# A change to a kernel

A Trainium2 kernel in Tile. Each change is traced through the code before it is run; then its result is given, and at the end why.

## The inputs

From the reference program:

~~~python
kernel_name = 'mk_gnn_resnorm_d4_gnn_r32_a3ec62'
~~~

The reference program's inputs, by name, type and shape:

~~~text
x: float32 [3125, 128]
src: int32 [100000]
dst: int32 [100000]
edge_attr_3: float32 [100000, 3]
edge_type_500: int32 [100000]
edge_type_8: int32 [100000]
node_type_4: int32 [3125]
L0_gnn_z: float32 [500, 64]
L0_gnn_Wc_w: float32 [192, 128]
L0_gnn_P_w: float32 [320, 128]
L0_gnn_y_w: float32 [128, 8]
L0_gnn_residual_weight: float32 [1]
L1_gnn_W1: float32 [128, 128]
L1_gnn_b1: float32 [128]
L1_gnn_W2: float32 [128, 128]
L1_gnn_b2: float32 [128]
L2_gnn_Wq: float32 [128, 128]
L2_gnn_Wk: float32 [128, 128]
L2_gnn_Wv: float32 [128, 128]
L2_gnn_We: float32 [3, 4]
L2_gnn_Wo: float32 [128, 128]
L2_gnn_bo: float32 [128]
L2_gnn_Wm: float32 [256, 128]
L2_gnn_bm: float32 [128]
L3_gnn_W_Q: float32 [4, 128, 128]
L3_gnn_W_K: float32 [4, 128, 128]
L3_gnn_W_V: float32 [4, 128, 128]
L3_gnn_W_edge: float32 [8, 128, 128]
L3_gnn_mu: float32 [8]
~~~

## The kernel

This version passes the check below. Parts that the changes do not touch are left out, as marked.

~~~python
from contextlib import ExitStack
import concourse.bass as bass
import concourse.tile as tile
from concourse import mybir
from concourse.masks import make_identity
from concourse._compat import with_exitstack
F32 = mybir.dt.float32
F16 = mybir.dt.float16
BF16 = mybir.dt.bfloat16
I32 = mybir.dt.int32
AF = mybir.ActivationFunctionType
OP = mybir.AluOpType
# ... lines 13 to 15 left out
P = 128
# ... lines 17 to 31 left out
R = 64
HC = 2 * D + H
NK = (PADREL + 1) // P
# ... lines 35 to 61 left out
def tile_gnn(ctx, tc, a, out):
    nc = tc.nc
    V, A, G, T = nc.vector, nc.scalar, nc.gpsimd, nc.tensor
    const = ctx.enter_context(tc.tile_pool(name="const", bufs=1))
# ... lines 66 to 68 left out
    slots = early.enter_context(tc.tile_pool(name="slots", bufs=1))
# ... lines 70 to 82 left out
    identb = const.tile([P, P], BF16, name="identb")
    V.tensor_copy(identb, ident)
# ... lines 85 to 93 left out
    before = const.tile([P, SUP * P], BF16, name="before")
# ... lines 95 to 119 left out
    class Keys:
# ... lines 121 to 157 left out
        def place(self, nm, base0, kw, ps, put):
            base = base0
            posi = kw.tile([P, EC], I32, name="posi", bufs=1)
            for c0 in range(0, EC, SUP):
# ... lines 162 to 176 left out
                for j in range(SUP):
                    T.transpose(ohT_ps[:, j, :], oh[:, j, :], identb)
# ... lines 179 to 198 left out
    def edge_table(key, unsorted, payload, between):
        table = dram.tile([E + ETAIL, PW], I32, name="edge_table")
        keep = const.tile([P, NT, 4], F32, name="order_sb_d")
        with tc.tile_pool(name="key_d", bufs=1) as kp, tc.tile_pool(name="kw_d", bufs=3) as kw, \
                tc.tile_pool(name="kps_d", bufs=1, space=PSUM) as ps:
# ... lines 204 to 300 left out
    zq = slots.tile([P, NK, 4 * R], BF16, name="zq")
    G.memset(zq[:, :, 3 * R:], 0.0)
    def tables(tp, ps):
# ... lines 304 to 338 left out
        table(a["L0_gnn_z"], NREL, R, zw[:R], z_tab, zq)
        table(a["x"], N, D, w0[:, D:D + HC], h_tab)
    with tc.tile_pool(name="edges", bufs=1) as ep:
# ... lines 342 to 377 left out
        with tc.tile_pool(name="fallp", bufs=1, space=PSUM) as ps:
# ... lines 379 to 382 left out
        with tc.tile_pool(name="tab", bufs=3) as tp:
# ... lines 384 to 386 left out
            self.node = late.tile([P, NT], I32, name=f"node_{nm}")
            V.tensor_copy(self.node, rec[:, :, 0])
            self.start = late.tile([P, NT], F32, name=f"start_{nm}")
            V.tensor_copy(self.start, rec[:, :, 1])
            self.deg = late.tile([P, NT], F32, name=f"deg_{nm}")
            V.tensor_copy(self.deg, rec[:, :, 2])
            self.type = late.tile([P, NT], F32, name=f"type_{nm}")
            V.tensor_copy(self.type, rec[:, :, 3])
            deg1 = late.tile([P, NT], F32, name=f"deg1_{nm}")
            V.tensor_scalar(deg1, self.deg, 1.0, None, op0=OP.max)
            self.rdeg = late.tile([P, NT], F32, name=f"rdeg_{nm}")
            V.reciprocal(self.rdeg, deg1)
        def ids(self, t):
            return self.node[:, t:t + 1]
    od = Order("d", order_d)
    over = late.tile([P, NT], F32, name="over")
    for t in range(NT):
        V.tensor_scalar(over[:, t:t + 1], od.deg[:, t:t + 1], float(W - 1 - CAP[t]), 0.0, op0=OP.add, op1=OP.max)
    most = late.tile([P, 1], F32, name="most")
    V.tensor_reduce(most, over, AX.X, OP.max)
    rounds = late.tile([1, 1], I32, name="rounds")
    with tc.tile_pool(name="overp", bufs=1, space=PSUM) as ps:
        most_ps = ps.tile([P, P], F32, name="most_ps")
        T.transpose(most_ps, most.to_broadcast([P, P]), ident)
        rounds0 = late.tile([1, 1], I32, name="rounds0")
        V.tensor_reduce(rounds0, most_ps[0:1, :], AX.X, OP.max)
        V.tensor_scalar(rounds, rounds0, 3, None, op0=OP.arith_shift_right)
    mask = late.tile([P, NS], F32, name="mask")
    rel = slots.tile([P, NS], I32, name="rel")
    srcx = late.tile([P, NS], I32, name="srcx")
    srclo = slots.tile([P, NS], F32, name="srclo")
    srchi = slots.tile([P, NS], BF16, name="srchi")
    pay_tab = dram.tile([P, NS * PW], I32, name="pay_tab")
    rel_tab = dram.tile([-(-NS // P) * P, P], F16, name="rel_tab")
    with tc.tile_pool(name="srcp", bufs=1) as sp, tc.tile_pool(name="srcq", bufs=2, space=PSUM) as ps:
        pay_sb = sp.tile([P, NS, PW], I32, name="pay_sb")
        start_i = sp.tile([P, NT], I32, name="start_i")
        V.tensor_copy(start_i, od.start)
        for t in range(NT):
            gather(pay_sb[:, OFF[t]:OFF[t + 1], :].rearrange("p s w -> p (s w)"), edge_tab, start_i[:, t:t + 1])
        nc.sync.dma_start(pay_tab, pay_sb.rearrange("p s w -> p (s w)"))
        srcs = sp.tile([P, NS], I32, name="srcs")
        for t in range(NT):
            sl = slice(OFF[t], OFF[t + 1])
            V.tensor_copy(srcx[:, sl], pay_sb[:, sl, 0])
            live = sp.tile([P, max(CAP)], F32, name="live", bufs=2)
            V.tensor_scalar(live[:, :CAP[t]], slotid[:, :CAP[t]], od.deg[:, t:t + 1], None, op0=OP.is_lt)
            V.tensor_scalar(mask[:, sl], live[:, :CAP[t]], -NEG, NEG, op0=OP.mult, op1=OP.add)
            V.scalar_tensor_tensor(rel[:, sl], pay_sb[:, sl, 1], float(-PADREL), live[:, :CAP[t]],
                                   op0=OP.add, op1=OP.mult)
            V.scalar_tensor_tensor(srcs[:, sl], pay_sb[:, sl, 0], float(-NP), live[:, :CAP[t]],
                                   op0=OP.add, op1=OP.mult)
        V.tensor_scalar(rel, rel, float(PADREL), None, op0=OP.add)
        V.tensor_scalar(srcs, srcs, float(NP), None, op0=OP.add)
        digit = sp.tile([P, NS], I32, name="digit")
        V.tensor_scalar(digit, srcs, 127, None, op0=OP.bitwise_and)
        V.tensor_scalar(srclo, digit, 1.0, None, op0=OP.add)
        V.tensor_scalar(digit, srcs, 7, None, op0=OP.arith_shift_right)
        V.tensor_copy(srchi, digit)
        relf = sp.tile([P, NS], F32, name="relf")
        V.tensor_copy(relf, rel)
        for o in range(0, NS, P):
            n = min(P, NS - o)
            rps = ps.tile([P, P], F32, name="rps")
            T.transpose(rps[:n], relf[:, o:o + n], ident)
            r16 = sp.tile([P, P], F16, name="r16", bufs=2)
            A.activation(r16[:n], rps[:n], AF.Copy)
            nc.sync.dma_start(rel_tab[o:o + n], r16[:n])
    c_tab = dram.tile([NCW * P, NT * CW], BF16, name="c_tab")
    c_at = c_tab.rearrange("(c p) (t w) -> t p c w", p=P, w=CW)
    outdeg = late.tile([P, NT], F32, name="outdeg")
    V.memset(outdeg, 0.0)
    crowd = late.tile([P, NT], F32, name="crowd")
    V.memset(crowd, 0.0)
    blk0 = {}
    for nb in sorted(set(NB)):
        blk0[nb] = late.tile([P, NT], F32, name=f"blk0_{nb}")
        G.iota(blk0[nb], pattern=[[nb * P, NT]], base=0, channel_multiplier=0, allow_small_or_imprecise_dtypes=True)
    SG = 8
    SE = max(NB) * CW // P
# ... lines 467 to 475 stand in the diff
        rf = pool.tile([P, 1], F32, name="c_rf")
        V.tensor_copy(rf, ri)
        for k in range(2):
# ... lines 479 to 485 stand in the diff
                V.tensor_tensor(to[:, i // 2:i // 2 + k, :, :w], nums[:, i:i + k * w]
                                .rearrange("p (b w) -> p b w", w=w).unsqueeze(2).to_broadcast([P, k, P, w]),
                                up[:, :, :w].unsqueeze(1).to_broadcast([P, k, P, w]), op=OP.is_equal)
    def counts(t, cp, ps, up):
        n, nb = CAP[t], NB[t]
        NA = NT * nb
        sl = slice(OFF[t], OFF[t + 1])
        oh = cp.tile([P, NT * max(CAP)], BF16, name="c_oh")[:, :NT * n]
        oh3 = oh.rearrange("p (j s) -> p j s", s=n)
        V.tensor_tensor(oh3, srchi[:, sl].unsqueeze(1).to_broadcast([P, NT, n]),
                        each_j[:, :, :n], op=OP.is_equal)
        inc = cp.tile([P, NT * max(CAP)], F32, name="c_inc")[:, :NT * n]
        inc3 = inc.rearrange("p (j s) -> p j s", s=n)
        V.tensor_tensor_scan(inc, oh, oh, 0.0, op0=OP.add, op1=OP.max)
        yield
        end = cp.tile([P, NT + 1], F32, name="c_end")
        V.memset(end[:, 0:1], 0.0)
        V.tensor_copy(end[:, 1:], inc3[:, :, n - 1])
        cnt = cp.tile([P, NT], BF16, name="c_cnt")
        V.tensor_sub(cnt, end[:, 1:], end[:, :NT])
        pre = ps.tile([P, 2, NT], F32, name="c_pre", tag="c_ps")
        T.matmul(pre[:, 0, :], upperb, cnt, start=True, stop=True)
        T.matmul(pre[:, 1, :], onesb, cnt, start=True, stop=True)
        V.scalar_tensor_tensor(crowd, pre[:, 1, :], float(-nb * P), crowd, op0=OP.add, op1=OP.max)
        bs = cp.tile([P, NT], F32, name="c_bs")
        V.tensor_sub(bs, pre[:, 0, :], end[:, :NT])
        V.tensor_add(bs, bs, blk0[nb])
        V.tensor_add(inc3, inc3, bs.unsqueeze(2).to_broadcast([P, NT, n]))
        V.tensor_mul(inc3, inc3, oh3)
        yield
        pos = cp.tile([P, max(CAP)], F32, name="c_pos")
        V.tensor_reduce(pos[:, :n], inc.rearrange("p (j s) -> p s j", s=n), AX.X, OP.add)
        posi = cp.tile([P, max(CAP)], I32, name="c_posi")
        V.tensor_scalar(posi[:, :n], pos[:, :n], -1.0, None, op0=OP.add)
        dig = cp.tile([P, 2, max(CAP)], I32, name="c_dig")
        V.tensor_scalar(dig[:, 0, :n], posi[:, :n], 127, None, op0=OP.bitwise_and)
        V.tensor_scalar(dig[:, 1, :n], posi[:, :n], 7, None, op0=OP.arith_shift_right)
        digb = cp.tile([P, 2, max(CAP)], BF16, name="c_digb")
        V.tensor_copy(digb[:, :, :n], dig[:, :, :n])
        perm = ps.tile([P, 2 * NAX], F32, name="c_perm", tag="c_ps")[:, :2 * NA]
        for s0 in range(0, n, SG):
            k = min(SG, n - s0)
            ohb = cp.tile([P, SG // 2, P, 2], BF16, name="c_ohb", bufs=2)
            one_hots(ohb, digb[:, 0, s0:s0 + k], k, up)
            oha = cp.tile([P, SG * 2 * NAX], BF16, name="c_oha")[:, :SG * 2 * NA]
            oha = oha.rearrange("p (s e a) -> p s e a", s=SG, e=2)
            V.tensor_tensor(oha[:, :k, 1, :], digb[:, 1, s0:s0 + k].unsqueeze(2).to_broadcast([P, k, NA]),
                            digits[:, :NA].unsqueeze(1).to_broadcast([P, k, NA]), op=OP.is_equal)
            for s in range(k):
                o = OFF[t] + s0 + s
                A.activation(oha[:, s, 0, :], oha[:, s, 1, :], AF.Copy, scale=srclo[:, o:o + 1])
            A.activation(oha[:, :k, 1, :], oha[:, :k, 1, :], AF.Copy, scale=rowid)
            yield
            for s in range(k):
                T.matmul(perm, ohb[:, s // 2, :, s % 2], oha[:, s].rearrange("p e a -> p (e a)"), start=(s0 + s == 0),
                         stop=(s0 + s == n - 1))
        ends = cp.tile([P, 2, NAX], BF16, name="c_ends")
        V.tensor_scalar(ends[:, 0, :NA], perm[:, :NA], -1.0, None, op0=OP.add)
        A.activation(ends[:, 1, :NA], perm[:, NA:], AF.Copy)
        cs = cp.tile([P, NP], BF16, name="c_sb")
        for c in range(NCW):
            w = min(CW, NP - c * CW)
            n2, e0 = nb * w // P, nb * CW // P * c
            yield
            ohs = cp.tile([P, SE // 2, P, 2], BF16, name="c_ohs", bufs=2)
            ohd = cp.tile([P, SE // 2, P, 2], BF16, name="c_ohd", bufs=2)
            for to, end in ((ohs, 0), (ohd, 1)):
                one_hots(to, ends[:, end, e0:e0 + n2], n2, up)
            cps = ps.tile([P, CW], F32, name="c_ps")
            for j in range(w // P):
                for i in range(nb):
                    b = nb * j + i
                    T.matmul(cps[:, j * P:(j + 1) * P], ohd[:, b // 2, :, b % 2], ohs[:, b // 2, :, b % 2],
                             start=(i == 0), stop=(i == nb - 1))
            A.activation(cs[:, c * CW:c * CW + w], cps[:, :w], AF.Copy)
        yield
        od_ps = ps.tile([P, NT], F32, name="c_od", tag="c_ps")
        for j in range(NT):
            T.matmul(od_ps[:, j:j + 1], cs[:, j * P:(j + 1) * P], onesb[:, :1], start=True, stop=True)
        V.tensor_add(outdeg, outdeg, od_ps)
# ... lines 566 to 613 left out
        acch = acc.rearrange("p (h d) -> p h d", h=heads)
        V.tensor_mul(acch, acch, corr.unsqueeze(2).to_broadcast([P, heads, D // heads]))
    def weigh(pool, acc, val, ex, n, heads):
        msg = pool.tile([P, W, D], F32, name="msg")
        V.tensor_tensor(msg[:, :n, :].rearrange("p s (h d) -> p s h d", h=heads),
                        val.rearrange("p s (h d) -> p s h d", h=heads),
                        ex.unsqueeze(3).to_broadcast([P, n, heads, D // heads]), op=OP.mult)
        u = pool.tile([P, D], F32, name="u", bufs=1)
        V.tensor_reduce(u, msg[:, :n, :].rearrange("p s d -> p d s"), AX.X, OP.add)
        V.tensor_add(acc, acc, u)
    def query(ps, q):
        qp = ps.tile([P, D], F32, name="qp", bufs=2)
        A.activation(qp, q, AF.Copy)
        return qp
    def transposed(pool, ps, x, name, tag="tp"):
        tp = ps.tile([P, P], F32, name="tp", tag=tag)
        T.transpose(tp, x, ident)
        xT = pool.tile([P, P], F32, name=name)
        A.activation(xT, tp, AF.Copy)
        return xT
    def layernorm(pool, dst, y, t):
        st = pool.tile([P, 6], F32, name="bn_st")
        V.bn_stats(st, y)
        mv = pool.tile([P, 2], F32, name="bn_mv")
        V.bn_aggr(mv, st)
        sd = pool.tile([P, 1], F32, name="bn_sd")
        V.tensor_scalar(sd, mv[:, 1:2], 1e-5, None, op0=OP.add)
        A.activation(sd, sd, AF.Sqrt)
        rs = pool.tile([P, 1], F32, name="bn_rs")
        V.reciprocal(rs, sd)
        if t == NT - 1:
            V.tensor_mul(rs, rs, real)
        V.tensor_scalar(dst, y, mv[:, 0:1], rs, op0=OP.subtract, op1=OP.mult)
    def row_of(pool, v, n, name):
        t = pool.tile([P, n], F32, name=name)
        nc.sync.dma_start(t, v.rearrange("(o n) -> o n", o=1).to_broadcast([P, n]))
        return t
    def put(table, o, t, rows):
        unordered(f"rows_{table.name}", scatter(table, o.ids(t), rows), "nodes differ")
    x1_tab = dram.tile([NP, D], F32, name="x1_tab")
    xq_tab = dram.tile([NP, 2 * D], F32, name="xq_tab")
    kv_tab = dram.tile([NP, 2 * D], F32, name="kv_tab")
    ktv_tab = dram.tile([NP, NET * 2 * D], F32, name="ktv_tab")
    u_tab = dram.tile([P, NT * 3 * D], BF16, name="u_tab")
    sums_tab = dram.tile([NP, D + R], F32, name="sums_tab")
    with tc.tile_pool(name="l0", bufs=2) as wp, tc.tile_pool(name="l0s", bufs=1) as sp, \
            tc.tile_pool(name="l0p", bufs=2, space=PSUM) as ps, tc.tile_pool(name="l0q", bufs=1, space=PSUM) as ps1, \
            tc.tile_pool(name="cnt", bufs=1) as cp:
        w1T = transposed(sp, ps1, load(sp, a["L1_gnn_W1"], "w1"), "w1T", "misc")
        rw = row_of(sp, a["L0_gnn_residual_weight"], 1, "rw")
        m = sp.tile([P, NT, H], F32, name="m")
        V.memset(m, LOW)
        l = sp.tile([P, NT, H], F32, name="l")
        V.memset(l, 0.0)
        nosum = sp.tile([P, D + R], F32, name="nosum")
        V.memset(nosum, 0.0)
        sums_at = sums_tab.rearrange("(t p) d -> t p d", p=P)
        nc.sync.dma_start(sums_tab.rearrange("(t p) d -> p t d", p=P),
                          nosum.unsqueeze(1).to_broadcast([P, NT, D + R]))
        def sums_of(t):
            az = wp.tile([P, D + R], F32, name="az")
            nc.sync.dma_start(az, sums_at[t])
            return az[:, :D], az[:, D:], az
        def prologue(t):
            x = wp.tile([P, D], F32, name="x")
            G.memset(x, 0.0)
            gather(x, a["x"], od.ids(t), bounds_check=N - 1, oob_is_err=False)
            xT = transposed(wp, ps1, x, "xT", "misc")
            pw = ps1.tile([P, D + HC + H], F32, name="pw", tag="misc")
            T.matmul(pw, xT, w0, start=True, stop=True)
            hw = wp.tile([P, D + HC + H], F32, name="hw")
            A.activation(hw, pw, AF.Copy)
            h1 = ps1.tile([P, P], F32, name="h1", tag="misc")
            T.matmul(h1, w0[:, :D], xT, start=True, stop=True)
            h1T = wp.tile([P, P], F32, name="h1T")
            A.activation(h1T, h1, AF.Copy)
            return x, hw, h1T
        def logits(pre, k, h1T, lg_ps):
            low = wp.tile([P, 4, P], F32, name="low")
            V.tensor_add(low[:, :k], pre[:, :k], h1T.unsqueeze(1).to_broadcast([P, k, P]))
# ... lines 694 to 699 stand in the diff
                V.tensor_add(v[:, :k], v[:, :k], v[:, n - k:n])
                n -= k
            if n == 2:
                V.tensor_add(v[:, 0] if last is None else last, v[:, 0], v[:, 1])
        def gathered(h1T, idx, rl, n, za, lg_ps):
            hs = wp.tile([P, W, HC], F32, name="hs", bufs=8)
            zs = wp.tile([P, W, HC + R], F32, name="zs")
            for s in range(n):
                gather(hs[:, s, :], h_tab, idx(s))
                gather(zs[:, s, :], z_tab, rl[:, s:s + 1])
            V.tensor_add(hs[:, :n], hs[:, :n], zs[:, :n, :HC])
            halved(zs[:, :, HC:], n)
            V.tensor_add(za, za, zs[:, 0, HC:])
            for s0 in range(0, n, 4):
                k = min(4, n - s0)
# ... lines 715 to 720 stand in the diff
            hs = wp.tile([P, W, HC], F32, name="hs", bufs=8)
            for s in range(n):
                gather(hs[:, s, :], h_tab, srcx[:, o + s:o + s + 1])
            rb = wp.tile([P, W * P], F16, name="rb")
            nc.sync.dma_start(rb[:, :n * P], rel_tab[o:o + n].rearrange("(o s) p -> o (s p)", o=1)
                              .to_broadcast([P, n * P]))
            zT = wp.tile([P, W * P], F32, name="zT")
            for s0 in range(0, n, 4):
                k = min(4, n - s0)
                cols = slice(s0 * P, (s0 + k) * P)
                oh = wp.tile([P, NK, 4 * P], BF16, name="oh")[:, :, :k * P]
                zps = ps1.tile([P, 4 * P], F32, name="zps")[:, :k * P]
                for i in range(NK):
                    V.tensor_scalar(oh[:, i], rb[:, cols], relid[:, i:i + 1], None, op0=OP.is_equal)
# ... lines 735 to 745 stand in the diff
                t_ps = ps1.tile([P, 3, HC - D], F32, name="t_ps")
                for s in range(k):
                    T.matmul(t_ps[:, s, :], zT[:, (s0 + s) * P:(s0 + s + 1) * P], zw[:, D:], start=True, stop=True)
                V.tensor_add(hs[:, s0:s0 + k, D:], hs[:, s0:s0 + k, D:], t_ps[:, :k])
            assert n == W
            zh = wp.tile([P, W // 2, P], F32, name="zh")
            V.tensor_add(zh, zT.rearrange("z (s p) -> z s p", p=P)[:, :W // 2],
                         zT.rearrange("z (s p) -> z s p", p=P)[:, W // 2:])
            halved(zh, W // 2, zbT if first else None)
            if not first:
                V.tensor_add(zbT, zbT, zh[:, 0])
            return hs
        def masked(lg_ps, hss, n, mk):
            lg = wp.tile([P, max(CAP), H], F32, name="lgs")
            for s0, w, hs in hss:
                V.tensor_add(lg[:, s0:s0 + w], lg_ps[:, s0:s0 + w], hs[:, :w, 2 * D:])
            V.tensor_add(lg[:, :n], lg[:, :n], mk.unsqueeze(2).to_broadcast([P, n, H]))
            return lg
        def spread(ac, hs, ex, n):
            val = hs[:, :n, D:2 * D]
            valh = val.rearrange("p s (h d) -> p s h d", h=H)
            V.tensor_tensor(valh, valh, ex.unsqueeze(3).to_broadcast([P, n, H, D // H]), op=OP.mult)
            halved(hs[:, :, D:2 * D], n)
            V.tensor_add(ac, ac, hs[:, 0, D:2 * D])
        def behind0(t, pl, mk, rl):
            _, _, h1T = prologue(t)
            ac, za, az = sums_of(t)
            lg_ps = ps1.tile([P, max(CAP), H], F32, name="lg")
            hs = gathered(h1T, lambda s: pl[:, s, 0:1], rl, W, za, lg_ps)
            lg = masked(lg_ps, [(0, W, hs)], W, mk)
            corr = softmax(wp, lg[:, :W], W, H, m[:, t, :], l[:, t, :])
# ... lines 777 to 784 stand in the diff
        steps = all_counts()
        n_steps = sum(4 + -(-CAP[t] // SG) + NCW for t in range(NT))
        done = 0.0
        ahead = prologue(0)
        for t in range(NT):
            n = CAP[t]
            x, hw, h1T = ahead
            ac, za, _ = sums_of(t)
            lg_ps = ps1.tile([P, max(CAP), H], F32, name="lg")
            zbT = wp.tile([P, P], F32, name="zbT")
            hss = []
            mults = by_matmul(t)
            for s0, w in chunks(t):
                o = OFF[t] + s0
                if s0 + w == n and t + 1 < NT:
                    ahead = prologue(t + 1)
                if s0 in mults:
                    hs = multiplied(h1T, o, w, zbT, s0 == min(mults), lg_ps[:, s0:s0 + w])
                else:
                    hs = gathered(h1T, lambda s: srcx[:, o + s:o + s + 1], rel[:, o:o + w], w, za, lg_ps[:, s0:s0 + w])
                hss.append((s0, w, hs))
# ... lines 806 to 811 stand in the diff
            faded(ac, corr, H)
            for s0, w, hs in hss:
                spread(ac, hs, lg[:, s0:s0 + w], w)
            zaT_ps = ps1.tile([P, P], F32, name="tp", tag="misc")
            T.transpose(zaT_ps[:R], za, ident)
            zaT = wp.tile([R, P], F32, name="zaT")
            A.activation(zaT, zaT_ps[:R], AF.Copy)
            zb_ps = ps1.tile([P, 2 * D], F32, name="zb_ps", tag="misc")
            T.matmul(zb_ps, zbT, zw[:, :2 * D], start=True, stop=False)
            T.matmul(zb_ps, zaT, zw[:R, :2 * D], start=False, stop=True)
            zb = wp.tile([P, 2 * D], F32, name="zb")
            V.tensor_scalar(zb, zb_ps, od.rdeg[:, t:t + 1], None, op0=OP.mult)
            self_ = wp.tile([P, 2 * D], F32, name="self")
            V.tensor_add(self_, hw[:, D:3 * D], zb)
            V.tensor_add(self_[:, :D], self_[:, :D], hw[:, :D])
            V.scalar_tensor_tensor(self_[:, :D], self_[:, :D], 0.2, self_[:, :D], op0=OP.mult, op1=OP.max)
            sT = transposed(wp, ps1, self_[:, :D], "xT", "misc")
            sl_ps = ps1.tile([P, H], F32, name="sl_ps", tag="misc")
            T.matmul(sl_ps, sT, yw, start=True, stop=True)
            sl = wp.tile([P, H], F32, name="sl")
            V.tensor_sub(sl, sl_ps, hw[:, D + HC:])
            mf = wp.tile([P, 3, H], F32, name="mf")
            V.tensor_max(mf[:, 0, :], sl, m[:, t, :])
            V.tensor_sub(mf[:, 1, :], sl, mf[:, 0, :])
            V.tensor_sub(mf[:, 2, :], m[:, t, :], mf[:, 0, :])
            A.activation(mf[:, 1:, :], mf[:, 1:, :], AF.Exp)
            V.tensor_mul(l[:, t, :], l[:, t, :], mf[:, 2, :])
            V.tensor_add(l[:, t, :], l[:, t, :], mf[:, 1, :])
            rl = wp.tile([P, H], F32, name="rcl")
            V.reciprocal(rl, l[:, t, :])
            V.tensor_mul(mf[:, 1:, :], mf[:, 1:, :], rl.unsqueeze(1).to_broadcast([P, 2, H]))
            def heads(ap):
                return ap.rearrange("p (h d) -> p h d", h=H)
            ts = self_[:, D:]
            V.tensor_mul(heads(ac), heads(ac), mf[:, 2, :].unsqueeze(2).to_broadcast([P, H, D // H]))
            V.tensor_mul(heads(ts), heads(ts), mf[:, 1, :].unsqueeze(2).to_broadcast([P, H, D // H]))
            V.tensor_add(ac, ac, ts)
            V.scalar_tensor_tensor(ac, x, rw, ac, op0=OP.mult, op1=OP.add)
            V.scalar_tensor_tensor(ac, ac, 0.2, ac, op0=OP.mult, op1=OP.max)
            has = wp.tile([P, 2], F32, name="has")
            V.tensor_scalar(has[:, 0:1], od.deg[:, t:t + 1], 0.0, None, op0=OP.is_gt)
            V.tensor_scalar(has[:, 1:2], od.deg[:, t:t + 1], 0.0, 1.0, op0=OP.is_le, op1=OP.add)
            V.tensor_scalar(ac, ac, has[:, 0:1], None, op0=OP.mult)
            y = wp.tile([P, D], F32, name="y")
            V.scalar_tensor_tensor(y, x, has[:, 1:2], ac, op0=OP.mult, op1=OP.add)
            x1 = wp.tile([P, D], F32, name="x1")
            layernorm(wp, x1, y, t)
            put(x1_tab, od, t, x1)
            x1T = transposed(wp, ps1, x1, "xT", "misc")
            u_ps = ps1.tile([P, D], F32, name="u_ps", tag="misc")
            T.matmul(u_ps, x1T, w1T, start=True, stop=True)
            u3 = wp.tile([P, 3, D], BF16, name="u3")
            A.activation(u3[:, 0, :], u_ps, AF.Copy)
            rest = wp.tile([P, D], F32, name="rest")
            V.tensor_sub(rest, u_ps, u3[:, 0, :])
            V.tensor_copy(u3[:, 1, :], rest)
            V.tensor_sub(u3[:, 2, :], rest, u3[:, 1, :])
            nc.sync.dma_start(u_tab[:, t * 3 * D:(t + 1) * 3 * D], u3.rearrange("p k d -> p (k d)"))
    with ExitStack() as ctx1, tc.tile_pool(name="l1", bufs=2) as wp, tc.tile_pool(name="l1s", bufs=1) as sp:
        u1 = sp.tile([P, NT, 3, D], BF16, name="u1")
        nc.sync.dma_start(u1, u_tab.rearrange("p (t k d) -> p t k d", t=NT, k=3))
        more = sp.tile([P, 1], F32, name="more")
        V.tensor_reduce(more, crowd, AX.X, OP.max)
        V.tensor_scalar(more, more, 0.0, None, op0=OP.is_gt)
        roundf = sp.tile([1, 1], F32, name="roundf")
        V.tensor_copy(roundf, rounds)
        generali = sp.tile([1, 1], I32, name="generali")
        V.tensor_add(generali, more[0:1, :], roundf)
        general = nc.values_load(generali, min_val=0, max_val=E)
        rows = sp.tile([1, 1], I32, name="rows")
        sums = sp.tile([P, NP], F32, name="sums")
        G.memset(sums, 0.0)
        with tc.If(general > 0):
            with tc.tile_pool(name="l1g", bufs=1) as gp, tc.tile_pool(name="l1gp", bufs=1, space=PSUM) as ps:
                V.memset(outdeg, 0.0)
                each = gp.tile([P, NP], F32, name="each")
                G.iota(each, pattern=[[1, NP]], base=0, channel_multiplier=0, allow_small_or_imprecise_dtypes=True)
                mostp = ps.tile([P, P], F32, name="mostp", tag="d")
                mostd = gp.tile([P, 1], F32, name="mostd")
                V.tensor_reduce(mostd, od.deg, AX.X, OP.max)
# ... lines 892 to 937 left out
        ps1 = ctx1.enter_context(tc.tile_pool(name="l1p", bufs=1, space=PSUM))
# ... lines 939 to 994 left out
    with tc.tile_pool(name="l2", bufs=2) as wp, tc.tile_pool(name="l2s", bufs=1) as sp, \
            tc.tile_pool(name="l2p", bufs=1, space=PSUM) as ps1:
# ... lines 997 to 1084 left out
        for t in range(NT):
            qp = query(ps1, qb[:, t, :])
            for s0, s1, run in segments(t):
                lg = wp.tile([P, max(CAP), H2], F32, name="lg")
                parts = []
                for c0, w in run:
                    o = OFF[t] + c0
                    parts.append(rows2(qp, pay_sb[:, o:o + w], w, lg[:, c0 - s0:c0 - s0 + w]))
# ... lines 1093 to 1134 left out
    with tc.tile_pool(name="l3", bufs=2) as wp, tc.tile_pool(name="l3s", bufs=1) as sp, \
            tc.tile_pool(name="l3p", bufs=1, space=PSUM) as ps1:
# ... lines 1137 to 1159 left out
        for t in range(NT):
# ... lines 1161 to 1164 left out
            for s0, w in chunks(t):
                o = OFF[t] + s0
                parts.append(rows3(qp, pay_sb[:, o:o + w], w, lg[:, s0:s0 + w, 0]))
# ... lines 1168 to 1195 left out
~~~

## The check

Each version is built for the chip and then run in the instruction-level simulator with its race detector on. The run must end, and the outputs must be finite and agree with the reference within bounds. A version can fail by a data race, a semaphore race, a deadlock, NaN or inf, wrong values, a read of memory that it has not written, or a refusal by the build. The simulator fills memory that was never written with NaN and refuses most reads of bytes that still belong to an earlier tile. Tile gives a tile its slot at its first write; tiles of one tag take their slots in the order in which the code first writes them, while other ready work may be reordered; a deadlock over slots is found when the kernel is built. The race detector takes semaphore waits and drains, with what follows from them, as order. Queue order serves between TensorE's matmuls and transposes, except in the row-tile case below; on another engine it does not order a compute instruction's write after an earlier compute instruction's read, whatever the distance. It also counts as data races, when nothing orders them, two engines on one PSUM bank and 32-partition quadrant, reads included; two matmuls from different row tiles of one tiling mode into one bank and quadrant; and two Pool instructions in which different Q7 cores both read or both write the same 16 partitions, the cores being counted from each operand's start partition. A wait on an engine's compute instruction covers its earlier compute instructions. Most reads of SBUF or PSUM bytes last written under another tensor's name are refused, padding included.

## Change 1, to the kernel above

~~~diff
--- before.py
+++ after.py
@@ -467,9 +467,11 @@
     each_j = slots.tile([P, NT, max(CAP)], BF16, name="each_j")
     V.tensor_copy(each_j, digits[:, :NT].unsqueeze(2).to_broadcast([P, NT, max(CAP)]))
     NAX = NT * max(NB)
+    spare_at = []
     def count_up(pool, ps):
-        up = ps.tile([P, P, 2], BF16, name="c_up")
-        of = up.rearrange("p d s -> p (d s)")
+        bank = ps.tile([P, 8 * P], BF16, name="c_up")
+        of = bank[:, :2 * P]
+        up = of.rearrange("p (d s) -> p d s", s=2)
         ri = pool.tile([P, 1], I32, name="c_ri")
         V.tensor_copy(ri, rowid)
         V.tensor_scalar(ri, ri, 1, None, op0=OP.arith_shift_right)
@@ -479,7 +481,10 @@
             row = pool.tile([P, P], BF16, name="c_row", bufs=2)
             V.tensor_scalar(row, onesb, rf, float(k * P // 2), op0=OP.mult, op1=OP.add)
             T.transpose(of[:, k * P:(k + 1) * P], row, identb)
-        return up
+        return up, bank[:, 4 * P:]
+    def idle(k):
+        for _ in range(k):
+            T.matmul(spare_at[0], identb, zq[:, :2].rearrange("p k r -> p (k r)"), start=True, stop=True)
     def one_hots(to, nums, n, up):
         for i, k, w in ((0, n // 2, 2), (n - n % 2, n % 2, 1)):
             if k:
@@ -694,6 +699,8 @@
             A.activation(low[:, :k], low[:, :k], AF.Relu)
             for s in range(k):
                 T.matmul(lg_ps[:, s, :], low[:, s, :], yw8, start=True, stop=True)
+            if spare_at:
+                idle(3)
         def halved(v, n, last=None):
             while n > 2:
                 k = n // 2
@@ -715,6 +722,8 @@
                 pre = ps.tile([P, 4, P], F32, name="pre")
                 for s in range(k):
                     T.transpose(pre[:, s, :], hs[:, s0 + s, :D], ident)
+                if spare_at:
+                    idle(3)
                 logits(pre, k, h1T, lg_ps[:, s0:s0 + k])
             return hs
         def multiplied(h1T, o, n, zbT, first, lg_ps):
@@ -735,11 +744,13 @@
                     for k2 in range(2):
                         T.matmul(zps, zq[:, i, 2 * R * k2:2 * R * (k2 + 1)], oh[:, i], start=(i + k2 == 0),
                                  stop=(i == NK - 1 and k2 == 1))
+                idle(3)
                 A.activation(zT[:, cols], zps, AF.Copy)
                 pre = ps.tile([P, 4, P], F32, name="pre")
                 T.matmul(pre[:, :k], zw[:, :D], zT[:, cols], start=True, stop=False)
                 for s in range(k):
                     T.matmul(pre[:, s, :], hs[:, s0 + s, :D], ident, start=False, stop=(s == k - 1))
+                idle(3)
                 logits(pre, k, h1T, lg_ps[:, s0:s0 + k])
             for s0 in range(0, n, 3):
                 k = min(3, n - s0)
@@ -777,8 +788,9 @@
             faded(ac, corr, H)
             spread(ac, hs, lg[:, :W], W)
             nc.sync.dma_start(sums_at[t], az)
+        up, spare = count_up(cp, ps1)
         behind(wp, behind0)
-        up = count_up(cp, ps1)
+        spare_at.append(spare)
         def all_counts():
             for t in range(NT):
                 yield from counts(t, cp, ps1, up)
@@ -806,6 +818,7 @@
                 done += n_steps * w / NS
                 while done > 0:
                     next(steps, None)
+                    idle(4)
                     done -= 1
             lg = masked(lg_ps, hss, n, mask[:, OFF[t]:OFF[t + 1]])
             corr = softmax(wp, lg[:, :n], n, H, m[:, t, :], l[:, t, :])
~~~

### Trace

1. The diff, hunk by hunk.
 - `count_up`: the PSUM tile `c_up` becomes `[P, 8 * P]` BF16. `of` is columns 0..255, and `up` is a `(d s)` view of it.
 - `count_up` now returns `up` and `bank[:, 4 * P:]`. The new `idle(k)` issues k matmuls with stationary `identb`, moving `zq[:, :2]` flattened, and output `spare_at[0]`.
 - `logits`: `idle(3)` if `spare_at` is non-empty.
 - `gathered`: the same guarded call after the transposes into `pre`.
 - `multiplied`: an unguarded `idle(3)` after the `zps` group and another after the `pre` group.
 - `count_up` moves ahead of `behind(wp, behind0)`, and `spare_at.append(spare)` follows it.
 - Main loop: `idle(4)` after each `next(steps, None)`.

2. PSUM space. The old tile held 128*2*2 = 512 bytes per partition and the new one 1024*2 = 2048 bytes. PSUM slots are padded to one 2 KiB bank, so the cost stays at one bank. The printed tags are `pre` with two buffers, then `misc`, `lg`, `zps`, `t_ps`, `c_ps` and `c_up`. That is 2 + 6 = 8 banks, which fits exactly.

3. Views. `of` is `[P, 256]`; `"p (d s) -> p d s", s=2` gives `[P, 128, 2]`, the old shape at the old addresses. The loop `for k in range(2)` transposes into `of[:, 0:128]` and `of[:, 128:256]`, covering all 256 elements. Each is 128 BF16 values from byte 0 or 256, so pairs fill aligned words. `one_hots` takes `up[:, :, :w]` as before. Columns 256..511 are never written, but nothing reads them.

4. Is `zq` wholly written before `idle` reads it? `zq` is `[P, NK, 256]`. `G.memset(zq[:, :, 3 * R:], 0.0)` writes columns 192..255, and `table(a["L0_gnn_z"], ..., zq)` takes the tile; its body is left out. The existing `zps` loop reads `zq[:, i, 2 * R * k2:2 * R * (k2 + 1)]` for k2 = 0 and 1, which is all 256 columns of every i. The new read touches no extra bytes of blocks 0 and 1. `identb` was written by `V.tensor_copy(identb, ident)`. Both operands are BF16, in SBUF, on 128 partitions.

5. Sizes of the new matmul. The moving operand has 2*256 = 512 columns, given NK >= 2; NK's constants are left out. `spare` is columns 512..1023, so 512 elements of two bytes from byte 1024 to 2047. Counts match (512 against 512) and the output stays in one bank. Had each element been FP32, 512 columns would need 2048 bytes, a whole bank. The fit in half a bank relies on a BF16 output.

6. Is that output type legal? `T.matmul(spare_at[0], identb, ..., start=True, stop=True)` is an ordinary matmul, not a transpose call, though its stationary operand is the identity. Its destination inherits BF16 from `bank`. The Trainium skill's "PSUM — Partial Sum Buffer" page gives TensorE's output on trn2 as fp32, transposes alone excepted, since those pass the input dtype through; a BF16 matmul output belongs to a later chip. The other printed matmul destinations are `pre`, `perm`, `cps`, `od_ps`, `zps`, `t_ps`, `pw`, `h1`, `zb_ps`, `sl_ps` and `u_ps`. Those whose allocation is printed are all F32. Among the PSUM tiles whose allocation is printed, BF16 appears only in `c_up`, filled by `T.transpose`. So the new instruction breaks an operand rule, and no line turns the call into a transpose. Which layer tests the rule is not in the printed lines.

7. When is it first built? `spare_at` is empty while `behind0` is traced, so `gathered` and `logits` skip it there. After the append, chunk 0 of t = 0 goes through `multiplied` or `gathered`. Either reaches an `idle(3)`: unguarded in the first, guarded but now true in the second. After that chunk, `done += n_steps * w / NS` makes `done` positive and `idle(4)` runs. The instruction is therefore certain to be emitted.

8. Does `idle` destroy an open accumulation? In `multiplied`, the first call follows `stop=(i == NK - 1 and k2 == 1)` and the second follows the last `start=False` matmul into `pre`. `start=True` clears bits of the `c_up` bank only. `perm` stays open across a `yield`, and `idle(4)` then runs between its groups; `perm` has tag `c_ps`, another bank. `up` holds finished data that is only read, and clearing bits leaves data alone. No sum is lost.

9. Could TensorE writing `spare` collide with VectorE reading `up`? Both lie in one bank and in all four quadrants, at disjoint bytes, so on timing alone this is a real collision candidate. Both are views of the single tile `bank`. Tile serializes same-bank accesses by two engines within a tensor, so each `idle` waits for earlier `one_hots` reads, and later reads wait for it. That costs time, not correctness. Successive `idle` matmuls write the same bytes from one full-array position on TensorE, in queue order.

10. The moved `count_up`. Its `c_ri`, `c_rf` and `c_row` tiles come from `cp`, which is open by then. `rowid`, `onesb` and `identb` are older constants. `behind0` allocates `misc`, `lg`, `pre` and `wp` tiles, none tagged `c_up`, so the bank is held but nobody in that block needs it. The body of `behind` is left out. `all_counts` passes `up`, now correctly unpacked from the pair.

11. Slots and deadlock. `idle` allocates no tile, so the order of first writes per tag changes only by `c_up` coming earlier. It waits on reads of `up` issued before it, which do not depend on it. No cycle forms. `zq` is still read by the matmul path in this same section, so its life is not visibly stretched past its pool.

12. Values. `spare` is read by nothing, so rounding there cannot reach an output.

13. Weighing. Space, initialisation, accumulation, bank order and slots all close. What stays open is the ordinary matmul with a BF16 PSUM destination, which the trn2 rule excludes and which every schedule contains. The forecast is a refusal at build. The remaining doubt is whether the builder tests this dtype; if it does not, the scratch data is harmless and the version should pass.

Verdict before the run: the build refuses it (chance of passing: 42 in 100).

### Result

The version was refused by the build.

~~~text
AssertionError: matmul output must be fp32 out.dtype=bfloat16
  line 1207, in kernel: tile_gnn(tc, aps, out)
  line 814, in tile_gnn: hs = multiplied(h1T, o, w, zbT, s0 == min(mults), lg_ps[:, s0:s0 + w])
  line 747, in multiplied: idle(3)
  line 487, in idle: T.matmul(spare_at[0], identb, zq[:, :2].rearrange("p k r -> p (k r)"), start=True, stop=True)
~~~

## Trying a fix

Step 6 found it: `out.dtype=bfloat16` is `spare_at[0]`, a slice of the BF16 `bank`, first reached at lines 747 and 487. The spare half bank needs F32, where 1024 bytes hold 256 columns; `up` must share that type, so ordinary matmuls must fill it too.

~~~diff
--- before.py
+++ after.py
@@ -470,5 +470,5 @@
     spare_at = []
     def count_up(pool, ps):
-        bank = ps.tile([P, 8 * P], BF16, name="c_up")
+        bank = ps.tile([P, 4 * P], F32, name="c_up")
         of = bank[:, :2 * P]
         up = of.rearrange("p (d s) -> p d s", s=2)
@@ -481,9 +481,9 @@
             row = pool.tile([P, P], BF16, name="c_row", bufs=2)
             V.tensor_scalar(row, onesb, rf, float(k * P // 2), op0=OP.mult, op1=OP.add)
-            T.transpose(of[:, k * P:(k + 1) * P], row, identb)
-        return up, bank[:, 4 * P:]
+            T.matmul(of[:, k * P:(k + 1) * P], row, identb, start=True, stop=True)
+        return up, bank[:, 2 * P:]
     def idle(k):
-        for _ in range(k):
-            T.matmul(spare_at[0], identb, zq[:, :2].rearrange("p k r -> p (k r)"), start=True, stop=True)
+        for _ in range(2 * k):
+            T.matmul(spare_at[0], identb, zq[:, 0], start=True, stop=True)
     def one_hots(to, nums, n, up):
         for i, k, w in ((0, n // 2, 2), (n - n % 2, n % 2, 1)):
~~~

Every output in `bank` is now F32. The bank stays 2048 bytes: 256 columns for `up`, 256 for the idle output, matching `zq[:, 0]`. `row` against `identb` yields its transpose with exact integers below 128, and SBUF use is unchanged. `idle` issues twice as many matmuls of half the width. Risks are the mixed BF16 and F32 comparison in `one_hots`, a left-out caller of `count_up` unpacking its result wrongly, and same-bank order between `up` reads and idle writes. Chance of passing: 83 in 100.

The patched version passed the check.

The pass confirms that F32 outputs in `bank` satisfy the build and that `one_hots` works with F32 `up`; the patched version was not run on a chip. It cures the fault, adds no wait beyond the shared bank's, and keeps every `idle` call. The cause's "`up` must share that type, so ordinary matmuls must fill it too" is too strong: only the idle output needs F32, and F32 `row` with `ident` could be transposed instead.

## Why change 1 failed

The deciding rule is the message's. The Trainium skill's "PSUM — Partial Sum Buffer" page agrees: on trn2 a matmul writes fp32, and only transposes write the input dtype.

Before the change the same tile was BF16 too, but only `T.transpose(of[:, k * P:(k + 1) * P], row, identb)` wrote into it, with BF16 input, so the exception covered every write.

On a chip. The build refuses this version, so no program exists and nothing reaches a chip.

The trace in hindsight. Step 6 decided it, from the BF16 `bank` and the fp32 output rule; step 7 showed that the instruction is always emitted.

One detail in step 6 is false: "The other printed matmul destinations are" is followed by a list that omits `lg_ps`, written by `T.matmul(lg_ps[:, s, :], low[:, s, :], yw8, start=True, stop=True)`. It is F32, so the finding stands. Step 11 says that the order of first writes changes only by `c_up` coming earlier; the first writes of `c_ri`, `c_rf` and `c_row` move with it, and the order within each tag stays the same, so its conclusion stands too.

The run of change 1 settles step 13's doubt whether the builder tests this dtype, and picks `multiplied` out of step 7's two routes. The patched version keeps the moved `count_up`, the full-bank tile and the shared bank, and its pass supports steps 2, 9, 10 and 11 for it. Steps 4, 5 and 10 leaned partly on left-out lines: the body of `table`, NK's constants, the body of `behind`. The patched `idle` reads only `zq[:, 0]`, so it no longer needs step 5's NK >= 2.

To carry over. When a change adds a matmul that writes into spare columns of an existing PSUM tile, check the dtype that the slice inherits: a BF16 slice of a tile that only transposes filled cannot be the output of an ordinary matmul on trn2. After a move to fp32, recount columns and start byte against the moving operand and the live data in the bank, and check what else writes and reads the tile in its new dtype.
